# A change to a kernel

A Trainium2 kernel in Tile. Each change is traced through the code before it is run; then its result is given, and at the end why.

## The inputs

From the reference program:

~~~python
kernel_name = 'mk_macaron_d1_jaxref_r8_a52be8'
_drawn_inputs = setup_inputs
def setup_inputs(seed: int=0):
    np.random.seed(seed)
    _w = jnp.asarray
    def _L0_attn_setup():
        import jax, jax.numpy as jnp
        import numpy as np
        E = 256
        H = 3
        key = jax.random.key(seed)
        ks = jax.random.split(key, 6)
        B, N = (4, 256)
        x = jax.random.normal(ks[0], (B, N, E), dtype=jnp.float32)
        Wq = jax.random.normal(ks[1], (H, E, E), dtype=jnp.float32) * 0.02
        Wk = jax.random.normal(ks[2], (H, E, E), dtype=jnp.float32) * 0.02
        Wv = jax.random.normal(ks[3], (H, E, E), dtype=jnp.float32) * 0.02
        fc_w = jax.random.normal(ks[4], (E, E), dtype=jnp.float32) * 0.02
        fc_b = jax.random.normal(ks[5], (E,), dtype=jnp.float32) * 0.02
        return {'x': x, 'Wq': Wq, 'Wk': Wk, 'Wv': Wv, 'fc_w': fc_w, 'fc_b': fc_b}
    _L0_attn_in = _L0_attn_setup()
    def _L0_ffn_setup():
        import jax, jax.numpy as jnp
        import numpy as np
        B, S, H = (1, 128, 256)
        F = 128
        E = 16
        K = 2
        NS = 1
        ROUTE_SCALE = 1.0
        key = jax.random.key(seed)
        ks = jax.random.split(key, 8)
        def w(k, shape, fan_in):
            return jax.random.normal(k, shape, jnp.float32) * fan_in ** (-0.5)
        return {'hidden_states': jax.random.normal(ks[0], (B, S, H), jnp.float32), 'gate_w': w(ks[1], (H, E), H), 'expert_bias': jnp.zeros((E,), jnp.float32), 'shared_gate_w': w(ks[2], (H, F * NS), H), 'shared_up_w': w(ks[3], (H, F * NS), H), 'shared_down_w': w(ks[4], (F * NS, H), F * NS), 'experts_gate_up': w(ks[5], (E, H, 2 * F), H), 'experts_down': w(ks[6], (E, F, H), F)}
    _L0_ffn_in = _L0_ffn_setup()
    _d = {'L0_attn_x': _L0_attn_in['x'], 'L0_attn_Wq': _L0_attn_in['Wq'], 'L0_attn_Wk': _L0_attn_in['Wk'], 'L0_attn_Wv': _L0_attn_in['Wv'], 'L0_attn_fc_w': _L0_attn_in['fc_w'], 'L0_attn_fc_b': _L0_attn_in['fc_b'], 'L0_ffn_gate_w': _L0_ffn_in['gate_w'], 'L0_ffn_expert_bias': _L0_ffn_in['expert_bias'], 'L0_ffn_shared_gate_w': _L0_ffn_in['shared_gate_w'], 'L0_ffn_shared_up_w': _L0_ffn_in['shared_up_w'], 'L0_ffn_shared_down_w': _L0_ffn_in['shared_down_w'], 'L0_ffn_experts_gate_up': _L0_ffn_in['experts_gate_up'], 'L0_ffn_experts_down': _L0_ffn_in['experts_down']}
    _x0 = _d['L0_attn_x']
    _d['L0_attn_x'] = jax.random.normal(jax.random.fold_in(jax.random.key(seed), 1), (4, 512, 256), dtype=_x0.dtype)
    del _x0
    return _d
def setup_inputs(seed=0):
    import zlib
    import numpy as np
    out = dict(_drawn_inputs(seed))
    spreads = {'L0_ffn_expert_bias': (0.0, 0.1)}
    factors = {'L0_attn_Wq': 8.0,
     'L0_attn_Wk': 8.0,
     'L0_attn_Wv': 6.719,
     'L0_attn_fc_w': 7.094,
     'L0_attn_fc_b': 4.942}
    for name, (base, spread) in spreads.items():
        noise = np.random.default_rng([zlib.crc32(name.encode()), seed]).standard_normal(out[name].shape)
        drawn = base * np.exp(spread * noise) if base else spread * noise
        out[name] = jnp.asarray(drawn.astype(out[name].dtype))
    for name, factor in factors.items():
        out[name] = (out[name] * factor).astype(out[name].dtype)
    return out
~~~

## The kernel

This version passes the check below. Parts that the changes do not touch are left out, as marked.

~~~python
from contextlib import ExitStack
from functools import partial
import concourse.bass as bass
import concourse.tile as tile
from concourse import mybir
from concourse.bass_types import dram_disjoint_views
from concourse._compat import with_exitstack
from concourse.masks import make_identity
F32 = mybir.dt.float32
BF16 = mybir.dt.bfloat16
F16 = mybir.dt.float16
I32 = mybir.dt.int32
AF = mybir.ActivationFunctionType
ALU = mybir.AluOpType
AX = mybir.AxisListType
P = 128
@with_exitstack
def tile_macaron_block(
    ctx: ExitStack,
    tc: tile.TileContext,
    x: bass.AP,
    Wq: bass.AP,
# ... lines 23 to 34 left out
):
    nc = tc.nc
    B, N, H = x.shape
    NH = Wq.shape[0]
    NE = gate_w.shape[1]
    F = shared_gate_w.shape[1]
    NJ = N // P
    NC = H // P
    NT = B * NJ
    NK = 2
    NS = (NK * NT * P + NE * (P - 1)) // P
    T = NT * P
    W = H + 2
    NF = -(-(NK * (NT - NJ) * P - NE * (P - 1)) // P)
    NA = NK * NT + NE // 2 + 2
    DONE = [
        max(NF + NE, (NK * (b + 1) * NJ * P + NE * (P - 1)) // P) for b in range(B)
    ]
    S = T + P
    ROWS = NE * S + P
    EPS = 1e-5
    BIG = 3.0e38
    MAGIC = 12582912.0
    WARM = 16
    CEIL = 0.5 - 1.0 / (2 * P)
    assert F == P and N == 512
    const = ctx.enter_context(tc.tile_pool(name="const", bufs=1))
    weights = ctx.enter_context(tc.tile_pool(name="weights", bufs=1))
    acts = ctx.enter_context(tc.tile_pool(name="acts", bufs=1))
    small = ctx.enter_context(tc.tile_pool(name="small", bufs=4))
    route = ctx.enter_context(tc.tile_pool(name="route", bufs=1))
    work = ctx.enter_context(tc.tile_pool(name="work", bufs=2))
    att = ctx.enter_context(tc.tile_pool(name="att", bufs=2))
    dram = ctx.enter_context(tc.tile_pool(name="dram", bufs=1, space=bass.MemoryType.DRAM))
    psum = ctx.enter_context(tc.tile_pool(name="psum", bufs=3, space=bass.MemoryType.PSUM))
    eps = const.tile([P, 1], F32, tag="eps", name="eps")
    nc.vector.memset(eps, EPS)
    root = const.tile([P, 1], F32, tag="root", name="root")
    nc.scalar.activation(root, eps, AF.Sqrt)
    idle = const.tile([P, 512], BF16, tag="idle", name="idle")
    nc.vector.memset(idle, 0.0)
    nothing = psum.tile([P, 512], F32, tag="mm", name="nothing")
    for _ in range(WARM):
        nc.tensor.matmul(nothing, idle[:, 0:P], idle, start=True, stop=True)
    xs = []
    for b in range(B):
        xb = acts.tile([P, NJ, H], F32, tag=f"x{b}", name=f"x{b}")
        rows = x[b].rearrange("(p j) h -> p j h", j=NJ)
        for j in range(0, NJ, 2 if b == 0 else NJ):
            js = slice(j, j + (2 if b == 0 else NJ))
            nc.sync.dma_start(out=xb[:, js], in_=rows[:, js])
        xs.append(xb)
    def load_rows(dram, name, eng):
        t = weights.tile([P, NC, dram.shape[1]], F32, tag=name, name=name)
        eng.dma_start(out=t, in_=dram.rearrange("(c p) f -> p c f", p=P))
        return t
    wr = load_rows(gate_w, "wr", nc.scalar)
    bias_bc = const.tile([P, NE], F32, tag="bias_bc", name="bias_bc")
# ... lines 93 to 95 left out
    sd = weights.tile([P, H], F32, tag="sd", name="sd")
    nc.scalar.dma_start(out=sd, in_=shared_down_w)
    fcb_bc = const.tile([P, H], F32, tag="fcb_bc", name="fcb_bc")
    nc.sync.dma_start(out=fcb_bc, in_=fc_b.partition_broadcast(P))
    fcw = load_rows(fc_w, "fcw", nc.sync)
    watts = []
    for i, w in enumerate((Wq, Wk, Wv)):
        wi = att.tile([P, NH, NC, H], F32, tag="ex", name=f"w{i}", bufs=3)
        nc.sync.dma_start(out=wi, in_=w.rearrange("h (c p) f -> p h c f", p=P))
        watts.append(wi)
    gu = weights.tile([P, NE, NC, 2 * F], F32, tag="gu", name="gu")
    dn = weights.tile([P, NE, H], F32, tag="dn", name="dn")
# ... lines 108 to 116 left out
    ident = const.tile([P, P], F32, tag="ident", name="ident")
    make_identity(nc, ident)
    def iota(name, pattern, base, mult, dtype=F32):
        n = 1
        for _, k in pattern:
            n *= k
        t = const.tile([P, n], dtype, tag=name, name=name)
        nc.gpsimd.iota(
            t, pattern=pattern, base=base, channel_multiplier=mult,
            allow_small_or_imprecise_dtypes=True,
        )
        return t
# ... lines 129 to 134 left out
    region = const.tile([P, NE], BF16, tag="region", name="region")
    nc.gpsimd.memset(region, 0.0)
    nc.gpsimd.tensor_copy(region[0:1, :], starts[0:1, 0:NE])
    nowhere = const.tile([P, W], F32, tag="nowhere", name="nowhere")
    nc.gpsimd.memset(nowhere, 0.0)
    nc.gpsimd.memset(nowhere[:, H : H + 1], 1.0e6)
    ones = const.tile([P, P], BF16, tag="ones", name="ones")
    nc.gpsimd.memset(ones, 1.0)
    one_e = const.tile([P, B * NE], F32, tag="one_e", name="one_e")
    nc.gpsimd.memset(one_e, 1.0)
    slots = iota("slots", [[1, B * NE + 1]], 0, 0)
    expert = iota("expert", [[0, B], [1, NE]], 0, 0)
    row = iota("row", [[0, 1]], 0, 1)
    before = const.tile([P, P], BF16, tag="before", name="before")
    nc.vector.tensor_scalar(before, col, row[:, 0:1], None, ALU.is_gt)
    groups = {}
    def mark(name, ins):
        groups.setdefault(name, []).append(ins)
        return ins
    def in_turn(*names):
        for one, two in zip(names, names[1:]):
            for ins in groups[two]:
                after(ins, groups[one][-1])
    def after(ins, other):
        info = mybir.DependencyInfo(mybir.DependencyClass.NoSync, mybir.DependencyReason.DATA)
        tc.add_manual_dep(ins.ins, other.ins.name, info, reason="order")
    def apart(ins, others):
        for other in others:
            tc.declare_no_dep(ins.ins, other.ins, reason="other rows")
    normed, rooted, copied, doubled = {}, {}, {}, {}
    def moments(b, n, on_act=False):
        mv = small.tile([P, NJ, 2], F32, tag="mv", name=f"mv_{n}")
        for j in range(NJ):
            st = small.tile([P, 6], F32, tag="st", name=f"st_{n}_{j}")
            nc.vector.bn_stats(out=st, in_=xs[b][:, j, :])
            nc.vector.bn_aggr(out=mv[:, j, :], in_=st)
        std = small.tile([P, NJ], F32, tag="std", name=f"std_{n}")
        rooted[n] = nc.scalar.activation(std, mv[:, :, 1], AF.Sqrt, bias=eps)
        rstd = small.tile([P, NJ], F32, tag="rstd", name=f"rstd_{n}")
        last = nc.vector.reciprocal(rstd, std)
        off = None
        if on_act:
            off = small.tile([P, NJ], F32, tag="off", name=f"off_{n}")
            last = nc.vector.scalar_tensor_tensor(
                off, mv[:, :, 0], -1.0, rstd, ALU.mult, ALU.mult
            )
        return mv, rstd, off, last
    def layernorm_T(b, which, dispatch=False, moms=None):
        n = f"{which}_{b}"
        rows = (
            partial(att.tile, tag="y", bufs=4) if n in ("ln0_2", "ln0_3")
            else partial(work.tile, tag="xn", bufs=4)
        )
        mv, rstd, off, _ = moms or moments(b, n)
        pts = [psum.tile([P, N], F32, tag="dn", name=f"pt_{n}_{c}") for c in range(NC)]
        xn = [rows([P, NJ, W], F32, name=f"xn_{n}_{k}") for k in range(NK if dispatch else 1)]
        for j in range(NJ):
            if off is not None and n != "ln0_1":
                nc.scalar.activation(
                    xn[0][:, j, 0:H], xs[b][:, j, :], AF.Identity,
                    bias=off[:, j : j + 1], scale=rstd[:, j : j + 1],
                )
            else:
                normed[n] = nc.vector.tensor_scalar(
                    xn[0][:, j, 0:H], xs[b][:, j, :], mv[:, j, 0:1], rstd[:, j : j + 1],
                    ALU.subtract, ALU.mult,
                )
            for c in range(NC):
                mark(f"T{n}", nc.tensor.transpose(
                    pts[c][:, j * P : (j + 1) * P], xn[0][:, j, c * P : (c + 1) * P], ident
                ))
        xnT = acts.tile([P, NC, N], F32, tag=f"xnT{b}", name=f"xnT_{n}")
        ins = nc.scalar.copy(xnT[:, 0, :], pts[0])
        if off is not None or n == "ln0_0":
            ins = nc.scalar.copy(xnT[:, 1, :], pts[1])
        else:
            nc.vector.tensor_copy(xnT[:, 1, :], pts[1])
        copied[n] = ins
        if dispatch:
            doubled[n] = nc.scalar.copy(xn[1][:, :, 0:H], xn[0][:, :, 0:H])
            after(doubled[n], ins)
        return xnT, xn
    class Ffn:
        def __init__(self, which):
            self.w = which
            self.xn_d = dram.tile([ROWS, W], F32, tag=f"xn_d_{which}", name=f"xn_d_{which}")
            self.y_d = dram.tile(
                [NK * T + NS * P, H], F32, tag=f"y_d_{which}", name=f"y_d_{which}"
            )
            self.xn_v = dram_disjoint_views(self.xn_d, NK * NT + NE)
            self.y_v = dram_disjoint_views(self.y_d, NS)
            self.xnT = {}
            self.psr = psum.tile([P, 512], F32, tag="rt", name=f"psr_{which}", bufs=1)
            self.seen = route.tile([P, B + 1, NE], BF16, tag=f"seen{which}", name=f"seen_{which}")
            nc.gpsimd.memset(self.seen[:, 0, :], 0.0)
            self.fill = nc.sync.dma_start(out=self.xn_d[NE * S : ROWS, :], in_=nowhere)
            nc.sync.dma_start(out=self.y_d[NK * T : NK * T + P, :], in_=nowhere[:, 0:H])
            n = NT * NE
            self.counts = self.psr[:, n : n + B * NE]
            self.tops = self.te("tops", (B + 1) * NE)
            self.used = self.te("used", B * NE)
            nc.gpsimd.memset(self.tops[:, 0:NE], 0.0)
            nc.gpsimd.memset(self.used[:, (B - 1) * NE :], 0.0)
            self.fetched, self.ys, self.flips, self.behind, self.routed = [], [], [], None, None
            self.scatters, self.blank, self.first, self.xgs = [[] for _ in range(B)], [], [], {}
            self.xn, self.s, self.got, self.up = {}, {}, {}, {}
        def scores(self, b, moms=None):
            w = self.w
            xnT, xn = layernorm_T(b, f"ln{w}", True, moms)
            self.xnT[b], self.xn[b] = xnT, xn
            for j in range(NJ):
                t = b * NJ + j
                for c in range(NC):
                    mark(f"S{w}_{b}", nc.tensor.matmul(
                        self.psr[:, t * NE : (t + 1) * NE],
                        xnT[:, c, j * P : (j + 1) * P],
                        wr[:, c, :],
                        start=(c == 0),
                        stop=(c == NC - 1),
                    ))
        def gate(self, b):
            s = self.s[b] = small.tile(
                [P, NJ, NE], F32, tag="s", name=f"s_{self.w}_{b}", bufs=3
            )
            self.gated = nc.scalar.activation(
                s,
                self.psr[:, b * NJ * NE : (b + 1) * NJ * NE].rearrange("p (t e) -> p t e", e=NE),
                AF.Sigmoid,
            )
        def router(self, b):
            w, s, xn = self.w, self.s[b], self.xn[b]
            ts = slice(b * NJ, (b + 1) * NJ)
            def t3(name):
                return small.tile([P, NJ, NE], F32, tag=name, name=f"{name}_{w}_{b}", bufs=2)
            def tk(name):
                return small.tile([P, NK, NJ], F32, tag=name, name=f"{name}_{w}_{b}", bufs=2)
            def t2(name):
                return small.tile([P, NJ], F32, tag=name, name=f"{name}_{w}_{b}", bufs=2)
            def over_e(t):
                return t.unsqueeze(2).to_broadcast([P, NJ, NE])
            def over_t(t):
                return t.unsqueeze(1).to_broadcast([P, NJ, NE])
            def over_k(t):
                return t.unsqueeze(1).to_broadcast([P, NK, NJ, NE])
            key = t3("key")
            ones_k = small.tile([P, NK, NJ, NE], BF16, tag="one", name=f"one_{w}_{b}", bufs=2)
            nc.vector.tensor_tensor(key, s, over_t(bias_bc), ALU.add)
            for k in range(NK):
                top, first = t2(f"top{k}"), t2(f"first{k}")
                eq, one = t3(f"eq{k}"), ones_k[:, k]
                nc.vector.tensor_reduce(top, key, AX.X, ALU.max)
# ... lines 286 to 291 left out
            rank = psum.tile([P, 512], F32, tag="rk", name=f"psk_{w}_{b}", bufs=1)
            n = NJ * NE
            def count(name, out, lhs, rhs, start=False, stop=False):
                mark(f"{name}{w}_{b}", nc.tensor.matmul(out, lhs, rhs, start=start, stop=stop))
# ... lines 296 to 305 left out
            rk = small.tile([P, NK, NJ, NE], F32, tag="rk", name=f"rk_{w}_{b}", bufs=2)
# ... lines 307 to 309 left out
            pos = small.tile([P, NK, NJ], I32, tag="pos", name=f"pos_{w}_{b}", bufs=2)
            nc.vector.tensor_copy(pos, r)
            new = small.tile([P, NE], F32, tag="new", name=f"new_{w}_{b}", bufs=2)
# ... lines 313 to 316 left out
            sk4 = small.tile([P, NK, NJ, NE], F32, tag="sk4", name=f"sk4_{w}_{b}", bufs=2)
# ... lines 318 to 324 left out
            for k in range(NK):
                self.last = nc.vector.scalar_tensor_tensor(
                    xn[k][:, :, H + 1], sk[:, k, :], 0.5, rec, ALU.mult, ALU.mult
                )
                nc.gpsimd.tensor_copy(xn[k][:, :, H], place[:, k, ts])
                for j in range(NJ):
                    ins = nc.gpsimd.indirect_dma_start(
                        out=self.xn_v[k * NT + b * NJ + j],
                        out_offset=bass.IndirectOffsetOnAxis(ap=pos[:, k, j : j + 1], axis=0),
                        in_=xn[k][:, j, :], in_offset=None,
                    )
                    apart(ins, [self.fill, *self.first])
                    self.scatters[b].append(ins)
        def count(self, b0, b1):
            for b in range(b0, b1):
                mark(f"C{self.w}_{b}", nc.tensor.matmul(
                    self.counts[:, b * NE : (b + 1) * NE], ones, self.seen[:, b + 1, :],
                    start=True, stop=True,
                ))
        def ends(self):
            self.end = route.tile([P, NE], I32, tag="end", name=f"end_{self.w}")
            self.last = nc.vector.tensor_tensor(
                self.end, self.counts[:, (B - 1) * NE :], starts[:, 0:NE], ALU.add
            )
        def blanks(self, e0=0, e1=NE, eng=nc.sync, kind=mybir.EngineType.SP):
            for e in range(e0, e1):
                r = nc.values_load(
                    self.end[0:1, e : e + 1], engines=(kind,),
                    min_val=0, max_val=NE * S - P,
                    skip_runtime_bounds_check_because="counts leave room for a tile",
                )
                ins = eng.dma_start(
                    out=self.xn_v[NK * NT + e][bass.ds(r, P), :], in_=nowhere
                )
                apart(ins, [self.fill, *self.first])
                self.blank.append(ins)
        def te(self, name, n=NE, dtype=F32):
            return route.tile([P, n], dtype, tag=name, name=f"{name}_{self.w}")
        def whole(self, name, out, x, off):
            n = x.shape[1]
            a, c = (self.te(f"{name}{i}", n) for i in "ac")
            nc.vector.tensor_scalar(a, x, 1.0 / P, off, ALU.mult, ALU.add)
            nc.vector.tensor_scalar(c, a, MAGIC, None, ALU.add)
            nc.vector.tensor_scalar(out, c, -MAGIC, None, ALU.add)
        def find(self, name, n, first):
            te = self.te
            k = n.shape[1]
# ... lines 372 to 395 left out
        def early(self):
            te = self.te
            k = (B - 1) * NE
            full, low, n, first, left = (
                te(i, m) for i, m in
                (("full", NE), ("low", B * NE), ("fn", k), ("ff", k), ("left", k))
            )
            self.whole("t", self.tops[:, NE : B * NE], self.counts[:, 0:k], CEIL)
            self.whole("f", full, self.counts[:, k - NE : k], -CEIL)
            nc.vector.tensor_tensor(
                low.rearrange("p (b e) -> p b e", e=NE),
                self.tops[:, 0 : B * NE].rearrange("p (b e) -> p b e", e=NE),
                full.unsqueeze(1).to_broadcast([P, B, NE]), ALU.min,
            )
            nc.vector.tensor_tensor(n, low[:, NE:], low[:, 0:k], ALU.subtract)
            nc.vector.scalar_tensor_tensor(
                first, self.tops[:, 0:k], float(P), starts[:, 0:k], ALU.mult, ALU.add
            )
            _, less, *self.at_first = self.find("f", n, first)
            nc.vector.tensor_scalar(left, less, float(NF), 0.0, ALU.add, ALU.max)
            nc.vector.tensor_tensor(self.used[:, 0:k], left, n, ALU.min)
        def table(self):
            te = self.te
            k = B * NE
            n, at, first = te("rn", k), te("ra", k), te("rf", k)
            self.whole("n", self.tops[:, k:], self.counts[:, k - NE : k], CEIL)
            nc.vector.tensor_tensor(n, self.tops[:, NE:], self.tops[:, 0:k], ALU.subtract)
            nc.vector.tensor_tensor(n, n, self.used, ALU.subtract)
            nc.vector.tensor_tensor(at, self.tops[:, 0:k], self.used, ALU.add)
            nc.vector.scalar_tensor_tensor(first, at, float(P), starts, ALU.mult, ALU.add)
            incl, _, *self.at_rest = self.find("n", n, first)
            self.tiles = te("tiles", 1, I32)
            nc.vector.tensor_copy(self.tiles, incl[:, k - 1 : k])
        def load(self, i):
            xg = work.tile([P, W], F32, tag="xg", name=f"xg_{self.w}_{i}", bufs=10)
# ... lines 431 to 435 left out
            )
            ins = nc.sync.dma_start(out=xg, in_=self.xn_d[bass.ds(r, P), :])
            if self.fetched and i < NA:
                after(ins, self.fetched[-1])
            if i < NF:
                apart(ins, [self.fill, *self.blank, *self.scatters[B - 1]])
                self.first.append(ins)
            self.xgs[i] = xg
        def loads(self):
            for i in range(NF):
                self.load(i)
        def shared_up(self, b):
            n = f"{self.w}_{b}"
            pg = psum.tile([P, N], F32, tag="mm", name=f"pg_{n}")
            pu = psum.tile([P, N], F32, tag="mm", name=f"pu_{n}")
            for ps, wt in ((pg, sg), (pu, su)):
                for c in range(NC):
                    mark(f"U{n}", nc.tensor.matmul(
                        ps, wt[:, c, :], self.xnT[b][:, c, :], start=(c == 0), stop=(c == NC - 1)
                    ))
            g = work.tile([P, N], F32, tag="g", name=f"g_{n}")
            self.opened = nc.scalar.activation(g, pg, AF.Sigmoid)
            self.up[b] = pg, pu, g
        def shared_down(self, b, cols=P):
            n = f"{self.w}_{b}"
            pg, pu, g = self.up.pop(b)
            h = work.tile([P, N], F32, tag="h", name=f"h_{n}")
            nc.vector.tensor_tensor(g, g, pg, ALU.mult)
            self.gated_up = nc.vector.tensor_tensor(h, g, pu, ALU.mult)
            for j0 in range(0, NJ, 2):
                po = psum.tile([P, 2, H], F32, tag="dn", name=f"po_{n}_{j0}")
                for j in (j0, j0 + 1):
                    for p0 in range(0, P, cols):
                        self.shared_on_pe = mark(f"D{n}", nc.tensor.matmul(
                            po[p0 : p0 + cols, j - j0, :],
                            h[:, j * P + p0 : j * P + p0 + cols], sd, start=True, stop=True,
                        ))
                xp = xs[b][:, j0 : j0 + 2, :]
                last = nc.vector.scalar_tensor_tensor(xp, po, 0.5, xp, ALU.mult, ALU.add)
            return last
        def shared(self, b, cols=P):
            self.shared_up(b)
            return self.shared_down(b, cols)
        def experts(self, i0, i1, at=None):
            w = self.w
            def turn(i, xg):
                pt = psum.tile([P, NC, P], F32, tag="dn", name=f"pxt_{w}_{i}")
                for c in range(NC):
                    ins = nc.tensor.transpose(pt[:, c, :], xg[:, c * P : (c + 1) * P], ident)
                    if self.behind is not None:
                        after(ins, self.behind)
                xt = work.tile([P, NC, P], F32, tag="xt", name=f"xt_{w}_{i}", bufs=3)
                nc.scalar.copy(xt, pt)
                return xt
            def up(i, xt):
                eidx, k = (self.at_first[0], i) if i < NF else (self.at_rest[0], i - NF)
                e = nc.values_load(
                    eidx[k : k + 1, 0:1], engines=(mybir.EngineType.PE,),
                    min_val=0, max_val=NE - 1,
                    skip_runtime_bounds_check_because="the table is a count of experts, clamped",
                )
                pg = psum.tile([P, 2 * F], F32, tag="mm", name=f"peg_{w}_{i}")
                for c in range(NC):
                    nc.tensor.matmul(
                        pg, xt[:, c, :], gu[:, bass.ds(e, 1), c, :],
                        start=(c == 0), stop=(c == NC - 1),
                    )
                sig = work.tile([P, F], F32, tag="sig", name=f"sig_{w}_{i}")
                h = work.tile([P, F], F32, tag="eh", name=f"eh_{w}_{i}", bufs=3)
# ... lines 505 to 510 left out
            def flip(i, e, h):
                pt = psum.tile([P, P], F32, tag="dn", name=f"pht_{w}_{i}")
                nc.tensor.transpose(pt, h, ident)
                hT = work.tile([P, P], F32, tag="hT", name=f"hT_{w}_{i}", bufs=3)
                self.flips.append(nc.vector.tensor_copy(hT, pt))
                return e, hT
            def down(i, xg, e, hT):
                py = psum.tile([P, H], F32, tag="mm", name=f"pey_{w}_{i}")
# ... lines 519 to 521 left out
                y = work.tile([P, H], F32, tag="ey", name=f"ey_{w}_{i}", bufs=8)
# ... lines 523 to 530 left out
            for i in range(i0, i1 + 3):
                if i < i1:
                    if i >= NF:
                        self.load(i)
                    tos[i] = work.tile([P, 1], I32, tag="to", name=f"to_{w}_{i}", bufs=8)
# ... lines 536 to 549 left out
        def more(self):
            n = nc.values_load(
                self.tiles[0:1, 0:1], min_val=0, max_val=NS - NF,
                skip_runtime_bounds_check_because="no routing has more tiles",
            )
            with tc.If(n > NA - NF):
                self.experts(NA, NS)
        def fetch(self, b, tile, parts=1):
            self.got[b] = ygs = [tile(k) for k in range(NK)]
            for j in range(0, NJ, NJ // parts):
                for k in range(NK):
                    js, r = slice(j, j + NJ // parts), k * T + b * N
                    rows = self.y_d[r : r + N, :].rearrange("(p j) h -> p j h", j=NJ)
                    ins = nc.sync.dma_start(out=ygs[k][:, js], in_=rows[:, js])
                    apart(ins, self.ys[DONE[b] :])
                    self.fetched.append(ins)
        def fetch_y(self, b, parts=1):
            self.fetch(b, lambda k: att.tile(
                [P, NJ, H], F32, tag="y", name=f"yg_{self.w}_{b}_{k}", bufs=4
            ), parts)
        def add(self, b, js=slice(0, NJ), behind=None):
            for yg in self.got[b]:
                ins = nc.vector.tensor_tensor(xs[b][:, js], xs[b][:, js], yg[:, js], ALU.add)
                if behind is not None:
                    after(ins, behind)
        def combine(self, b):
            self.fetch_y(b)
            self.add(b)
    ffn = Ffn(0)
    m = [moments(0, "ln0_0")]
    ffn.scores(0, m[0])
    with tc.issue_after(normed["ln0_0"].ins), tc.issue_after(copied["ln0_0"].ins):
        m.append(moments(1, "ln0_1", True))
    with tc.issue_after(rooted["ln0_1"].ins):
        ffn.gate(0)
    ffn.scores(1, m[1])
    after(copied["ln0_1"], ffn.gated)
    after(doubled["ln0_0"], ffn.gated)
    with tc.issue_after(normed["ln0_1"].ins):
        ffn.router(0)
    ffn.gate(1)
    after(doubled["ln0_1"], ffn.gated)
    with tc.issue_after(ffn.last.ins):
        ffn.router(1)
    with tc.issue_after(ffn.last.ins), tc.issue_after(ffn.gated.ins):
        m.extend(moments(b, f"ln0_{b}", True) for b in (2, 3))
    A, G = [], []
    def weigh(name, h, res, lhs, rhs, by):
        t = weights.tile([P, NC, H], F32, tag=f"{name}{h}", name=f"{name}{h}")
        pw = psum.tile([P, NC, H], F32, tag="mm", name=f"pw{name}{h}")
        for ec in range(NC):
            for c in range(NC):
                mark(f"{name}{h}{ec}", nc.tensor.matmul(
                    pw[:, ec, :], lhs[:, c, ec * P : (ec + 1) * P], rhs[:, c, :],
                    start=(c == 0), stop=(c == NC - 1),
                ))
        nc.scalar.mul(t, pw, by)
        res.append(t)
    with tc.issue_after(doubled["ln0_1"].ins):
        for h in range(NH):
            weigh("A", h, A, watts[0][:, h], watts[1][:, h], float(H) ** -0.5)
        fcT = weights.tile([P, NC, H], F32, tag="fcT", name="fcT")
        for c in range(NC):
            pt = psum.tile([P, H], F32, tag="dn", name=f"ptfc_{c}")
            for o in range(NC):
                mark("fcT", nc.tensor.transpose(
                    pt[:, o * P : (o + 1) * P], fcw[:, o, c * P : (c + 1) * P], ident
                ))
            nc.scalar.copy(fcT[:, c, :], pt)
        for h in range(NH):
            weigh("G", h, G, watts[2][:, h], fcT, 1.0 / NH)
    for b in (2, 3):
        ffn.scores(b, m[b])
        with tc.issue_after(rooted["ln0_3"].ins):
            ffn.gate(b)
    ffn.shared_up(0)
    with tc.issue_after(m[3][3].ins):
        ffn.router(2)
    with tc.issue_after(ffn.last.ins):
        ffn.shared_down(0)
    with tc.issue_after(ffn.gated_up.ins):
        ffn.router(3)
    ffn.count(0, B)
    with tc.issue_after(ffn.last.ins):
        ffn.ends()
    with tc.issue_after(ffn.last.ins):
        ffn.shared(1)
    with tc.issue_after(ffn.gated_up.ins):
        ffn.early()
    with tc.issue_after(ffn.last.ins):
        done = ffn.shared(2)
    with tc.issue_after(done.ins):
        ffn.table()
    in_turn(
        "Tln0_0", "S0_0", "Tln0_1", "S0_1", "K0_0", "L0_0", "A00", "A01", "A10", "K0_1", "A11",
        "L0_1", "A20", "A21", "fcT", "G00", "G01", "G10", "G11", "G20", "G21",
        "Tln0_2", "S0_2", "Tln0_3", "S0_3", "K0_2", "L0_2", "U0_0", "K0_3", "L0_3", "C0_0",
        "C0_1", "C0_2", "C0_3", "D0_0", "U0_1", "D0_1", "U0_2", "D0_2",
    )
    ffn.blanks(0, NE // 2)
    with tc.issue_after(ffn.blank[-1].ins):
        ffn.loads()
    with tc.issue_after(ffn.first[-1].ins):
        ffn.blanks(NE // 2, NE)
    def add(f, b, j):
        return lambda: f.add(b, slice(j, j + 1), f.flips[-1])
    late = DONE[0] + 12
    ffn.experts(0, NA, {late: lambda: ffn.fetch_y(0)} | {
# ... lines 658 to 660 left out
    ffn2 = Ffn(1)
    att_xnT = {}
    att_xnT[0], _ = layernorm_T(0, "lna")
    ffn.shared(3)
    for b in range(B):
        xnT = att_xnT[b]
        fcb4 = fcb_bc.unsqueeze(1).to_broadcast([P, NJ, H])
        nc.gpsimd.tensor_tensor(xs[b], xs[b], fcb4, ALU.add)
        ys = []
        for h in range(NH):
            y = att.tile([P, NC, N], F32, tag="y", name=f"y_{b}_{h}", bufs=4)
            for fc in range(NC):
                py = psum.tile([P, N], F32, tag="mm", name=f"py_{b}_{h}_{fc}")
                for c in range(NC):
                    nc.tensor.matmul(
                        py, A[h][:, c, fc * P : (fc + 1) * P], xnT[:, c, :],
                        start=(c == 0), stop=(c == NC - 1),
                    )
                nc.vector.tensor_copy(y[:, fc, :], py)
            ys.append(y)
        es, rzs = [], []
        for h in range(NH):
            ex = att.tile([P, NJ, N], F32, tag="ex", name=f"ex_{b}_{h}", bufs=3)
            nmax = small.tile([P, NJ], F32, tag="nmax", name=f"nmax_{b}_{h}")
            z = small.tile([P, NJ], F32, tag="z", name=f"z_{b}_{h}")
            rz = small.tile([P, NJ], F32, tag="rz", name=f"rz_{b}_{h}")
            for m in range(NJ):
                pscore = psum.tile([P, N], F32, tag="mm", name=f"psc_{b}_{h}_{m}")
                for c in range(NC):
                    nc.tensor.matmul(
                        pscore, xnT[:, c, m * P : (m + 1) * P], ys[h][:, c, :],
                        start=(c == 0), stop=(c == NC - 1),
                    )
                nc.vector.tensor_reduce(
                    nmax[:, m : m + 1], pscore, AX.X, ALU.max, negate=True
                )
                nc.scalar.activation(
                    ex[:, m, :], pscore, AF.Exp,
                    bias=nmax[:, m : m + 1], accum_out=z[:, m : m + 1],
                )
            nc.vector.reciprocal(rz, z)
            es.append(ex)
            rzs.append(rz)
        if b + 1 < B:
            ffn.combine(b + 1)
            att_xnT[b + 1], _ = layernorm_T(b + 1, "lna")
        if b > 0:
            ffn2.scores(b - 1)
            ffn2.gate(b - 1)
            ffn2.router(b - 1)
            if b == B - 1:
                ffn2.count(0, B - 1)
# ... lines 713 to 715 left out
        for h in range(NH):
            v = att.tile([P, NJ, H], F32, tag="y", name=f"v_{b}_{h}", bufs=4)
            for m in range(NJ):
                pv = psum.tile([P, H], F32, tag="mm", name=f"pv_{b}_{h}_{m}")
                for c in range(NC):
                    nc.tensor.matmul(
                        pv, xnT[:, c, m * P : (m + 1) * P], G[h][:, c, :],
                        start=(c == 0), stop=(c == NC - 1),
                    )
                nc.vector.tensor_scalar(
                    v[:, m, :], pv, rzs[h][:, m : m + 1], None, ALU.mult
                )
            vs.append(v)
        for j in range(NJ):
            pa = psum.tile([P, H], F32, tag="dn", name=f"pa_{b}_{j}")
            for h in range(NH):
                for m in range(NJ):
                    nc.tensor.matmul(
                        pa, es[h][:, m, j * P : (j + 1) * P], vs[h][:, m, :],
                        start=(h == 0 and m == 0), stop=(h == NH - 1 and m == NJ - 1),
                    )
            xj = xs[b][:, j, :]
            nc.vector.tensor_tensor(xj, xj, pa, ALU.add)
    ffn2.scores(B - 1)
    ffn2.gate(B - 1)
    ffn2.router(B - 1)
    ffn2.count(B - 1, B)
    with tc.issue_after(ffn2.last.ins):
        ffn2.ends()
        ffn2.routed = ffn2.last
        ffn2.table()
    ffn2.blanks()
    ffn2.shared(0)
    def fetch2(b):
        if b < 3:
            y2 = att.tile([P, NK, NJ, H], F32, tag="ex", name=f"y2_{b}", bufs=3)
            ffn2.fetch(b, lambda k: y2[:, k])
        else:
            ffn2.fetch_y(b, 2)
    def store(b, js=slice(0, NJ)):
        after(nc.sync.dma_start(
            out=out[b].rearrange("(p j) h -> p j h", j=NJ)[:, js, :], in_=xs[b][:, js, :]
        ), ffn2.fetched[-1])
    def between():
        with tc.issue_after(ffn2.downed.ins):
            ffn2.shared(1)
        ffn2.behind = ffn2.shared_on_pe
# ... lines 763 to 775 left out
    ffn2.got[2] = [y0]
# ... lines 777 to 783 left out
_INS = [
# ... lines 785 to 788 left out
_OUTS = [((4, 512, 256), "float32")]
def kernel(**inputs):
# ... lines 791 to 797 left out
    for name in _INS:
        a = _np.ascontiguousarray(inputs[name])
        arrays[f"in_{name}_dram"] = a
        args.append(nc.dram_tensor(f"in_{name}_dram", a.shape, _mybir.dt.from_np(a.dtype), kind="ExternalInput").ap())
    for i, (shape, dtype) in enumerate(_OUTS):
        dt = _mybir.dt.from_np(_np.dtype(dtype))
        args.append(nc.dram_tensor(f"out_{i}_dram", shape, dt, kind="ExternalOutput").ap())
# ... lines 805 to 810 left out
~~~

## The check

Each version is built for the chip and then run in the instruction-level simulator with its race detector on. The run must end, and the outputs must be finite and agree with the reference within bounds. A version can fail by a data race, a semaphore race, a deadlock, NaN or inf, wrong values, a read of memory that it has not written, or a refusal by the build. The simulator fills memory that was never written with NaN and refuses most reads of bytes that still belong to an earlier tile. Tile gives a tile its slot at its first write; tiles of one tag take their slots in the order in which the code first writes them, while other ready work may be reordered; a deadlock over slots is found when the kernel is built. The race detector takes semaphore waits and drains, with what follows from them, as order. Queue order serves between TensorE's matmuls and transposes, except in the row-tile case below; on another engine it does not order a compute instruction's write after an earlier compute instruction's read, whatever the distance. It also counts as data races, when nothing orders them, two engines on one PSUM bank and 32-partition quadrant, reads included; two matmuls from different row tiles of one tiling mode into one bank and quadrant; and two Pool instructions in which different Q7 cores both read or both write the same 16 partitions, the cores being counted from each operand's start partition. A wait on an engine's compute instruction covers its earlier compute instructions. Most reads of SBUF or PSUM bytes last written under another tensor's name are refused, padding included.

## Change 1, to the kernel above

~~~diff
--- before.py
+++ after.py
@@ -55,7 +55,7 @@
     EPS = 1e-5
     BIG = 3.0e38
     MAGIC = 12582912.0
-    WARM = 16
+    WARM = {"Z0": 16, "Z1": 2, "Z2": 4, "Z3": 2}
     CEIL = 0.5 - 1.0 / (2 * P)
     assert F == P and N == 512
     const = ctx.enter_context(tc.tile_pool(name="const", bufs=1))
@@ -74,8 +74,15 @@
     idle = const.tile([P, 512], BF16, tag="idle", name="idle")
     nc.vector.memset(idle, 0.0)
     nothing = psum.tile([P, 512], F32, tag="mm", name="nothing")
-    for _ in range(WARM):
-        nc.tensor.matmul(nothing, idle[:, 0:P], idle, start=True, stop=True)
+    groups = {}
+    def mark(name, ins):
+        groups.setdefault(name, []).append(ins)
+        return ins
+    def keep_warm(name, n):
+        for _ in range(n):
+            mark(name, nc.tensor.matmul(nothing, idle[:, 0:P], idle, start=True, stop=True))
+    for name, n in WARM.items():
+        keep_warm(name, n)
     xs = []
     for b in range(B):
         xb = acts.tile([P, NJ, H], F32, tag=f"x{b}", name=f"x{b}")
@@ -147,10 +154,6 @@
     row = iota("row", [[0, 1]], 0, 1)
     before = const.tile([P, P], BF16, tag="before", name="before")
     nc.vector.tensor_scalar(before, col, row[:, 0:1], None, ALU.is_gt)
-    groups = {}
-    def mark(name, ins):
-        groups.setdefault(name, []).append(ins)
-        return ins
     def in_turn(*names):
         for one, two in zip(names, names[1:]):
             for ins in groups[two]:
@@ -161,7 +164,7 @@
     def apart(ins, others):
         for other in others:
             tc.declare_no_dep(ins.ins, other.ins, reason="other rows")
-    normed, rooted, copied, doubled = {}, {}, {}, {}
+    normed, rooted, copied = {}, {}, {}
     def moments(b, n, on_act=False):
         mv = small.tile([P, NJ, 2], F32, tag="mv", name=f"mv_{n}")
         for j in range(NJ):
@@ -169,7 +172,7 @@
             nc.vector.bn_stats(out=st, in_=xs[b][:, j, :])
             nc.vector.bn_aggr(out=mv[:, j, :], in_=st)
         std = small.tile([P, NJ], F32, tag="std", name=f"std_{n}")
-        rooted[n] = nc.scalar.activation(std, mv[:, :, 1], AF.Sqrt, bias=eps)
+        rooted[n] = mark(f"root {n}", nc.scalar.activation(std, mv[:, :, 1], AF.Sqrt, bias=eps))
         rstd = small.tile([P, NJ], F32, tag="rstd", name=f"rstd_{n}")
         last = nc.vector.reciprocal(rstd, std)
         off = None
@@ -181,19 +184,19 @@
         return mv, rstd, off, last
     def layernorm_T(b, which, dispatch=False, moms=None):
         n = f"{which}_{b}"
+        mv, rstd, off, _ = moms or moments(b, n)
+        pts = [psum.tile([P, N], F32, tag="dn", name=f"pt_{n}_{c}") for c in range(NC)]
         rows = (
             partial(att.tile, tag="y", bufs=4) if n in ("ln0_2", "ln0_3")
             else partial(work.tile, tag="xn", bufs=4)
         )
-        mv, rstd, off, _ = moms or moments(b, n)
-        pts = [psum.tile([P, N], F32, tag="dn", name=f"pt_{n}_{c}") for c in range(NC)]
         xn = [rows([P, NJ, W], F32, name=f"xn_{n}_{k}") for k in range(NK if dispatch else 1)]
         for j in range(NJ):
             if off is not None and n != "ln0_1":
-                nc.scalar.activation(
+                mark(f"norm {n}", nc.scalar.activation(
                     xn[0][:, j, 0:H], xs[b][:, j, :], AF.Identity,
                     bias=off[:, j : j + 1], scale=rstd[:, j : j + 1],
-                )
+                ))
             else:
                 normed[n] = nc.vector.tensor_scalar(
                     xn[0][:, j, 0:H], xs[b][:, j, :], mv[:, j, 0:1], rstd[:, j : j + 1],
@@ -204,15 +207,12 @@
                     pts[c][:, j * P : (j + 1) * P], xn[0][:, j, c * P : (c + 1) * P], ident
                 ))
         xnT = acts.tile([P, NC, N], F32, tag=f"xnT{b}", name=f"xnT_{n}")
-        ins = nc.scalar.copy(xnT[:, 0, :], pts[0])
+        ins = mark(f"copy {n}", nc.scalar.copy(xnT[:, 0, :], pts[0]))
         if off is not None or n == "ln0_0":
-            ins = nc.scalar.copy(xnT[:, 1, :], pts[1])
+            ins = mark(f"copy {n}", nc.scalar.copy(xnT[:, 1, :], pts[1]))
         else:
             nc.vector.tensor_copy(xnT[:, 1, :], pts[1])
         copied[n] = ins
-        if dispatch:
-            doubled[n] = nc.scalar.copy(xn[1][:, :, 0:H], xn[0][:, :, 0:H])
-            after(doubled[n], ins)
         return xnT, xn
     class Ffn:
         def __init__(self, which):
@@ -252,15 +252,18 @@
                         start=(c == 0),
                         stop=(c == NC - 1),
                     ))
+        def double(self, b):
+            a, c = self.xn[b]
+            mark(f"double {self.w}_{b}", nc.scalar.copy(c[:, :, 0:H], a[:, :, 0:H]))
         def gate(self, b):
             s = self.s[b] = small.tile(
                 [P, NJ, NE], F32, tag="s", name=f"s_{self.w}_{b}", bufs=3
             )
-            self.gated = nc.scalar.activation(
+            self.gated = mark(f"gate {self.w}_{b}", nc.scalar.activation(
                 s,
                 self.psr[:, b * NJ * NE : (b + 1) * NJ * NE].rearrange("p (t e) -> p t e", e=NE),
                 AF.Sigmoid,
-            )
+            ))
         def router(self, b):
             w, s, xn = self.w, self.s[b], self.xn[b]
             ts = slice(b * NJ, (b + 1) * NJ)
@@ -346,10 +349,10 @@
             self.last = nc.vector.tensor_tensor(
                 self.end, self.counts[:, (B - 1) * NE :], starts[:, 0:NE], ALU.add
             )
-        def blanks(self, e0=0, e1=NE, eng=nc.sync, kind=mybir.EngineType.SP):
+        def blanks(self, e0=0, e1=NE, eng=nc.sync):
             for e in range(e0, e1):
                 r = nc.values_load(
-                    self.end[0:1, e : e + 1], engines=(kind,),
+                    self.end[0:1, e : e + 1], engines=(eng.engine,),
                     min_val=0, max_val=NE * S - P,
                     skip_runtime_bounds_check_because="counts leave room for a tile",
                 )
@@ -454,14 +457,15 @@
                         ps, wt[:, c, :], self.xnT[b][:, c, :], start=(c == 0), stop=(c == NC - 1)
                     ))
             g = work.tile([P, N], F32, tag="g", name=f"g_{n}")
-            self.opened = nc.scalar.activation(g, pg, AF.Sigmoid)
+            mark(f"open {n}", nc.scalar.activation(g, pg, AF.Sigmoid))
             self.up[b] = pg, pu, g
-        def shared_down(self, b, cols=P):
-            n = f"{self.w}_{b}"
-            pg, pu, g = self.up.pop(b)
-            h = work.tile([P, N], F32, tag="h", name=f"h_{n}")
+        def shared_gate(self, b):
+            pg, pu, g = self.up[b]
+            h = self.up[b] = work.tile([P, N], F32, tag="h", name=f"h_{self.w}_{b}")
             nc.vector.tensor_tensor(g, g, pg, ALU.mult)
-            self.gated_up = nc.vector.tensor_tensor(h, g, pu, ALU.mult)
+            self.last = nc.vector.tensor_tensor(h, g, pu, ALU.mult)
+        def shared_down(self, b, cols=P, behind=None):
+            n, h = f"{self.w}_{b}", self.up.pop(b)
             for j0 in range(0, NJ, 2):
                 po = psum.tile([P, 2, H], F32, tag="dn", name=f"po_{n}_{j0}")
                 for j in (j0, j0 + 1):
@@ -472,9 +476,12 @@
                         ))
                 xp = xs[b][:, j0 : j0 + 2, :]
                 last = nc.vector.scalar_tensor_tensor(xp, po, 0.5, xp, ALU.mult, ALU.add)
+                if behind is not None:
+                    after(last, behind)
             return last
         def shared(self, b, cols=P):
             self.shared_up(b)
+            self.shared_gate(b)
             return self.shared_down(b, cols)
         def experts(self, i0, i1, at=None):
             w = self.w
@@ -578,20 +585,17 @@
     ffn = Ffn(0)
     m = [moments(0, "ln0_0")]
     ffn.scores(0, m[0])
-    with tc.issue_after(normed["ln0_0"].ins), tc.issue_after(copied["ln0_0"].ins):
+    with tc.issue_after(normed["ln0_0"].ins):
         m.append(moments(1, "ln0_1", True))
-    with tc.issue_after(rooted["ln0_1"].ins):
-        ffn.gate(0)
-    ffn.scores(1, m[1])
-    after(copied["ln0_1"], ffn.gated)
-    after(doubled["ln0_0"], ffn.gated)
+    ffn.gate(0)
+    with tc.issue_after(copied["ln0_0"].ins):
+        ffn.scores(1, m[1])
+    ffn.double(0)
+    ffn.double(1)
     with tc.issue_after(normed["ln0_1"].ins):
         ffn.router(0)
     ffn.gate(1)
-    after(doubled["ln0_1"], ffn.gated)
     with tc.issue_after(ffn.last.ins):
-        ffn.router(1)
-    with tc.issue_after(ffn.last.ins), tc.issue_after(ffn.gated.ins):
         m.extend(moments(b, f"ln0_{b}", True) for b in (2, 3))
     A, G = [], []
     def weigh(name, h, res, lhs, rhs, by):
@@ -599,58 +603,69 @@
         pw = psum.tile([P, NC, H], F32, tag="mm", name=f"pw{name}{h}")
         for ec in range(NC):
             for c in range(NC):
-                mark(f"{name}{h}{ec}", nc.tensor.matmul(
+                mark(f"{name}{h}", nc.tensor.matmul(
                     pw[:, ec, :], lhs[:, c, ec * P : (ec + 1) * P], rhs[:, c, :],
                     start=(c == 0), stop=(c == NC - 1),
                 ))
-        nc.scalar.mul(t, pw, by)
+        mark(f"by {name}{h}", nc.scalar.mul(t, pw, by))
         res.append(t)
-    with tc.issue_after(doubled["ln0_1"].ins):
-        for h in range(NH):
-            weigh("A", h, A, watts[0][:, h], watts[1][:, h], float(H) ** -0.5)
-        fcT = weights.tile([P, NC, H], F32, tag="fcT", name="fcT")
-        for c in range(NC):
-            pt = psum.tile([P, H], F32, tag="dn", name=f"ptfc_{c}")
-            for o in range(NC):
-                mark("fcT", nc.tensor.transpose(
-                    pt[:, o * P : (o + 1) * P], fcw[:, o, c * P : (c + 1) * P], ident
-                ))
-            nc.scalar.copy(fcT[:, c, :], pt)
-        for h in range(NH):
-            weigh("G", h, G, watts[2][:, h], fcT, 1.0 / NH)
-    for b in (2, 3):
-        ffn.scores(b, m[b])
-        with tc.issue_after(rooted["ln0_3"].ins):
-            ffn.gate(b)
+    def weigh_A(h):
+        weigh("A", h, A, watts[0][:, h], watts[1][:, h], float(H) ** -0.5)
+    weigh_A(0)
     ffn.shared_up(0)
     with tc.issue_after(m[3][3].ins):
+        ffn.router(1)
+    with tc.issue_after(ffn.last.ins):
+        ffn.shared_gate(0)
+    weigh_A(1)
+    ffn.scores(2, m[2])
+    ffn.gate(2)
+    weigh_A(2)
+    ffn.scores(3, m[3])
+    ffn.double(2)
+    ffn.double(3)
+    with tc.issue_after(ffn.last.ins):
         ffn.router(2)
+    ffn.gate(3)
     with tc.issue_after(ffn.last.ins):
-        ffn.shared_down(0)
-    with tc.issue_after(ffn.gated_up.ins):
         ffn.router(3)
+    fcT = weights.tile([P, NC, H], F32, tag="fcT", name="fcT")
+    for c in range(NC):
+        pt = psum.tile([P, H], F32, tag="dn", name=f"ptfc_{c}")
+        for o in range(NC):
+            mark("F", nc.tensor.transpose(
+                pt[:, o * P : (o + 1) * P], fcw[:, o, c * P : (c + 1) * P], ident
+            ))
+        mark("by F", nc.scalar.copy(fcT[:, c, :], pt))
+    for h in range(NH):
+        weigh("G", h, G, watts[2][:, h], fcT, 1.0 / NH)
     ffn.count(0, B)
     with tc.issue_after(ffn.last.ins):
         ffn.ends()
+    ffn.shared_up(1)
     with tc.issue_after(ffn.last.ins):
-        ffn.shared(1)
-    with tc.issue_after(ffn.gated_up.ins):
         ffn.early()
     with tc.issue_after(ffn.last.ins):
-        done = ffn.shared(2)
+        ffn.shared_gate(1)
+    ffn.shared_down(0, behind=ffn.last)
+    done = ffn.shared_down(1, behind=ffn.last)
     with tc.issue_after(done.ins):
         ffn.table()
     in_turn(
-        "Tln0_0", "S0_0", "Tln0_1", "S0_1", "K0_0", "L0_0", "A00", "A01", "A10", "K0_1", "A11",
-        "L0_1", "A20", "A21", "fcT", "G00", "G01", "G10", "G11", "G20", "G21",
-        "Tln0_2", "S0_2", "Tln0_3", "S0_3", "K0_2", "L0_2", "U0_0", "K0_3", "L0_3", "C0_0",
-        "C0_1", "C0_2", "C0_3", "D0_0", "U0_1", "D0_1", "U0_2", "D0_2",
+        "Z0", "Tln0_0", "Z1", "S0_0", "Tln0_1", "Z2", "K0_0", "Z3", "L0_0", "S0_1", "A0", "U0_0",
+        "K0_1", "Tln0_2", "A1", "L0_1", "S0_2", "A2", "Tln0_3", "S0_3", "F", "K0_2", "L0_2", "G0",
+        "D0_0", "G1", "K0_3", "L0_3", "C0_0", "C0_1", "C0_2", "C0_3", "G2", "U0_1", "D0_1",
+    )
+    in_turn(
+        "root ln0_0", "copy ln0_0", "root ln0_1", "gate 0_0", "copy ln0_1", "double 0_0",
+        "gate 0_1", "root ln0_2", "root ln0_3", "norm ln0_2", "double 0_1", "by A0", "open 0_0",
+        "copy ln0_2", "norm ln0_3", "by A1", "gate 0_2", "copy ln0_3", "double 0_2", "gate 0_3",
+        "by A2", "double 0_3", "by F", "by G0", "by G1", "by G2", "open 0_1",
     )
     ffn.blanks(0, NE // 2)
     with tc.issue_after(ffn.blank[-1].ins):
         ffn.loads()
-    with tc.issue_after(ffn.first[-1].ins):
-        ffn.blanks(NE // 2, NE)
+    ffn.blanks(NE // 2, NE, nc.scalar)
     def add(f, b, j):
         return lambda: f.add(b, slice(j, j + 1), f.flips[-1])
     late = DONE[0] + 12
@@ -661,7 +676,8 @@
     ffn2 = Ffn(1)
     att_xnT = {}
     att_xnT[0], _ = layernorm_T(0, "lna")
-    ffn.shared(3)
+    for b in range(B // 2, B):
+        ffn.shared(b)
     for b in range(B):
         xnT = att_xnT[b]
         fcb4 = fcb_bc.unsqueeze(1).to_broadcast([P, NJ, H])
@@ -706,6 +722,7 @@
             att_xnT[b + 1], _ = layernorm_T(b + 1, "lna")
         if b > 0:
             ffn2.scores(b - 1)
+            ffn2.double(b - 1)
             ffn2.gate(b - 1)
             ffn2.router(b - 1)
             if b == B - 1:
@@ -737,6 +754,7 @@
             xj = xs[b][:, j, :]
             nc.vector.tensor_tensor(xj, xj, pa, ALU.add)
     ffn2.scores(B - 1)
+    ffn2.double(B - 1)
     ffn2.gate(B - 1)
     ffn2.router(B - 1)
     ffn2.count(B - 1, B)
~~~

### Trace

1. The diff, in order.
   - WARM becomes four groups Z0..Z3 (16, 2, 4, 2) of matmuls into `nothing` (psum tag mm). `groups`/`mark` move up.
   - `moments`, norms, copies, gates and opens on ScalarE get marks; the `rows` choice moves below `moments`.
   - The copy into `xn[1]` moves from `layernorm_T` to `double`.
   - `blanks` takes its engine from `eng.engine`.
   - `shared_down` splits into `shared_gate` (tag h, sets `self.last`) and `shared_down(behind=)`.
   - The opening is reordered, with two `in_turn` chains (TensorE and ScalarE).
   - The second half of the blanks goes to `nc.scalar`, without `issue_after`.
   - `shared(2)` moves after the experts, beside `shared(3)`; ffn2 gets `double` calls.

2. Names in the chains: is any key missing? `root ln0_b` comes from n = `ln0_b`; `open 0_0` from n = `0_0`; `A0`, `by A0`, `F`, `by F` from the new marks. `norm ln0_2` and `norm ln0_3` exist because their moments pass `True`; `norm ln0_1` runs on VectorE and is not listed. `copy ln0_0` has two entries through `n == "ln0_0"`. K and L were keys of the old chain; their lines are partly left out (router). Every visible key exists.

3. Can the longer life of `nothing` starve mm (3 slots)? First-write order in code: nothing, pwA0, pg0, pu0, pwA1, pwA2, pwG0, pwG1, pwG2, pg1, pu1. The TensorE chain gives Z3, L0_0, S0_1, A0, U0_0, A1, A2, G0, G1, G2, U0_1: the same order.
   - `pu0` takes the slot of `nothing`, free after Z3, which precedes A0.
   - `pwA1` needs `by A0`. On ScalarE that follows `double 0_1`, `norm ln0_2`, `root ln0_3`. The roots need moments 2 and 3, issued behind `router(0)`'s last; `router(0)` needs K0_0 and L0_0, both before A0.
   - `pwA2` needs `by A1` or the release of pg0. `by A1` follows `norm ln0_3`, which needs no TensorE work later than A1.
   - G0 needs `by A2`, or `shared_gate(0)`, which follows `router(1)` and hence L0_1, earlier on TensorE.
   - pg1 and pu1 need slots that `by A2`, `by G0`, `by G1`, `by G2` free; G2 is before U0_1. No circle.

4. Can dn (3 slots) jam, since `after(last, behind)` holds the `po` reads of batch 0 until `shared_gate(1)`? Order: pt of ln0_0..ln0_3 (two each), ptfc 0 and 1, po_0_0, po_0_2, po_1_0, po_1_2.
   - Tln0_2 needs `copy ln0_1`, early on ScalarE. Tln0_3 needs `copy ln0_2`, behind `open 0_0`, whose U0_0 is earlier. F needs `copy ln0_3`, behind `gate 0_2`, whose S0_2 is earlier.
   - At D0_0 the two po tiles take two slots and stay. TensorE then runs G1, K0_3, L0_3, C, G2, U0_1, none on dn. `open 0_1` reads pg1, `shared_gate(1)` runs behind `early`, then the two adds free dn. D0_1 is after U0_1, so po_1_2 gets its slot. It ends.

5. Is there a circle through the single bank `psr` (tag rt)? Tile serializes two engines in one bank. S0_1 waits for `gate 0_0`, which needs no TensorE work later than S0_0. S0_2 waits for `gate 0_1`, which follows `double 0_0` and S0_1. S0_3 waits for `gate 0_2`, behind `by A1`; A1 precedes S0_2 on TensorE. C0_0 waits for `gate 0_3`, after S0_3. The bank is therefore also never shared at one moment by TensorE and ScalarE.

6. ScalarE's chain contains edges against code order: `double 0_1` is written before `gate(1)` and `moments(2)`, yet waits on `norm ln0_2`. Does a data edge run the other way? `norm ln0_2` reads xs[2], `off`, `rstd`, and writes tag y, still unused. Its moments wait on `router(0)`'s last, which touches `xn` of batch 0; `double 0_0`, the only possible predecessor there, is placed before `root ln0_2`. `router(1)` may wait for `double 0_1`, but it comes after m[3]. The earlier version's `after(doubled["ln0_0"], ffn.gated)` is also an edge against code order, so such an edge can be expressed; acyclicity rests on the edges traced here.

7. First-write order of tags xn and y. xn: ln0_0_0, ln0_1_0, then `double(0)`, `double(1)`: four tiles, four slots. y: `norm ln0_2`, `norm ln0_3`, `double 0_2`, `double 0_3`: again four, in the chain's order. In ffn2 `double` follows `scores` directly, before any other xn tile. Scatter reads `xn[k][:, j, :]`: columns 0:H from `double` for k = 1, H from GpSimd, H+1 from VectorE. All are written under that name before the scatter in code order, so Tile makes the waits.

8. VectorE chain: router(0), moments 2/3, router(1), shared_gate(0), router(2), router(3), ends, early, shared_gate(1), adds, table. `shared_gate(0)` overwrites `ffn.last`, so `router(2)` queues behind it; it needs `open 0_0`, long done. K0_2 is after F on TensorE; F needs `copy ln0_3` only. `by F` sits behind `double 0_3`, and G0 comes after L0_2, so nothing that router(2) needs waits on G0. Whether `early` resets `last` is not visible (find is partly left out); either value is an earlier VectorE instruction.

9. Blanks on ScalarE: is `_loads_` against blank writes a race? `apart(ins, [self.fill, *self.first])` removes the dependence on the first NF loads. Blank e writes P rows from `end[e]`, above all counted rows of expert e; the first loads take only full tiles counted from batches 0..2, below `end`. S = T + P leaves room, so expert regions stay apart. Loads with i >= NF keep their dependence on blanks, whichever queue issued them. The Trainium skill states that SP and ACT DMAs are both HWDGE on the same engines, with order only by completion semaphores; Tile places those waits for undeclared pairs. ScalarE reads `end` from SBUF, which it may. Engine attribute: `eng.engine` replaces a hard-coded SP for the same default.

10. `shared(2)` moved: it reads `xnT[2]` (tag xnT2), rewritten only by `layernorm_T(2, "lna")` in loop trip b = 1, later in code. xs[2] receives its add before `combine(2)`. `att_xnT[0]` rewrites xnT0, whose reader U0_0 is long past. Removed names `opened`, `gated_up`, `doubled` have no printed use left; lines in kernel and experts are partly left out.

11. Space and PSUM: no tile is enlarged; banks stay 3 + 3 + 1 + 1 = 8. `nothing` is written only by TensorE.

12. Weighing: slot circles were the main danger, and each closes in steps 3 to 6. The riskiest new access is the ScalarE-queued blanks beside the undeclared first loads; the rows above `end[e]` close it. What remains is a hidden use of a removed name or an unseen order in the router. The forecast is a pass.

Verdict before the run: it passes the check (chance of passing: 82 in 100).

### Result

The version passed the check.

## Why change 1 passed

A near version deadlocked:

~~~text
DeadlockException: Deadlock detected!
Tile tops_1_2555 (needed by I-2557, InstMemset from kernel.py::240) is waiting for a slot of tag 'tops' of pool 'route' (bufs=1); all of that tag's slots are held by tops_0_189.
Tile used_1_2556 (needed by I-2558, InstMemset from kernel.py::241) is waiting for a slot of tag 'used' of pool 'route' (bufs=1); all of that tag's slots are held by used_0_190.
If the tiles on a line above must be live at the same time, raise bufs= for their tag or give some of them another tag.
  line 818, in kernel: with _tile.TileContext(nc) as tc:
~~~

From that version to this one (the hunks that bear on the fault; 3 others are left out):

~~~diff
--- before.py
+++ after.py
@@ -214,8 +214,4 @@
             nc.vector.tensor_copy(xnT[:, 1, :], pts[1])
         copied[n] = ins
-        if dispatch:
-            after(mark(
-                f"double {n}", nc.scalar.copy(xn[1][:, :, 0:H], xn[0][:, :, 0:H])
-            ), ins)
         return xnT, xn
     class Ffn:
@@ -257,4 +253,7 @@
                         stop=(c == NC - 1),
                     ))
+        def double(self, b):
+            a, c = self.xn[b]
+            mark(f"double {self.w}_{b}", nc.scalar.copy(c[:, :, 0:H], a[:, :, 0:H]))
         def gate(self, b):
             s = self.s[b] = small.tile(
@@ -592,4 +591,6 @@
     with tc.issue_after(copied["ln0_0"].ins):
         ffn.scores(1, m[1])
+    ffn.double(0)
+    ffn.double(1)
     with tc.issue_after(normed["ln0_1"].ins):
         ffn.router(0)
@@ -620,8 +621,10 @@
     ffn.scores(2, m[2])
     ffn.gate(2)
+    weigh_A(2)
+    ffn.scores(3, m[3])
+    ffn.double(2)
+    ffn.double(3)
     with tc.issue_after(ffn.last.ins):
         ffn.router(2)
-    weigh_A(2)
-    ffn.scores(3, m[3])
     ffn.gate(3)
     with tc.issue_after(ffn.last.ins):
@@ -655,8 +658,8 @@
     )
     in_turn(
-        "root ln0_0", "copy ln0_0", "root ln0_1", "gate 0_0", "copy ln0_1", "double ln0_0",
-        "gate 0_1", "root ln0_2", "root ln0_3", "norm ln0_2", "double ln0_1", "by A0", "open 0_0",
-        "copy ln0_2", "norm ln0_3", "by A1", "gate 0_2", "copy ln0_3", "double ln0_2", "gate 0_3",
-        "by A2", "double ln0_3", "by F", "by G0", "by G1", "by G2", "open 0_1",
+        "root ln0_0", "copy ln0_0", "root ln0_1", "gate 0_0", "copy ln0_1", "double 0_0",
+        "gate 0_1", "root ln0_2", "root ln0_3", "norm ln0_2", "double 0_1", "by A0", "open 0_0",
+        "copy ln0_2", "norm ln0_3", "by A1", "gate 0_2", "copy ln0_3", "double 0_2", "gate 0_3",
+        "by A2", "double 0_3", "by F", "by G0", "by G1", "by G2", "open 0_1",
     )
     ffn.blanks(0, NE // 2)
~~~

The delicate place is the first-write order of tags `xn` and `y` against the ScalarE chain. Both tags have four slots, so space does not decide. The deciding rule, from the check's text, is that tiles of one tag are first written in code order.

In the near version `double` stood inside `layernorm_T`, so `xn[1]` of one batch was written in code before `xn[0]` of the next. The chain asked for the opposite. For `xn`: "copy ln0_1" stands before "double ln0_0", and that copy needs the transposes of the `normed` write of batch 1, whose tile comes after the doubled one of batch 0. For `y`: "norm ln0_3" stands before "double ln0_2", while tag order wants the double first. Each is a circle.

In the passing version `ffn.double(0)` follows `ffn.scores(1, m[1])`, and `ffn.double(2)` follows `ffn.scores(3, m[3])`, so tag order and chain agree. `weigh_A(2)` and `scores(3)` moved ahead of `router(2)`, so the doubles still precede the router that scatters their rows.

The message names neither tag. Likely `tops_0` and `used_0` were still held because their readers in `early` and `table` stood behind the circle, so the memsets of `Ffn(1)` are only where it surfaced. Moving `rows` below `moments` is inert, since a slot comes at the first write.

On a chip. No chip run of this version is shown, and a pass in the simulator leaves that open.

The trace in hindsight. The forecast was right. Step 7 decided it: its order for `y`, "in the chain's order", is what the near version breaks. For `xn` it listed a correct order but did not set it against "copy ln0_1" before "double 0_0", the other circle.

Two steps are false. Step 10 says that tag `xnT2` is "rewritten only by `layernorm_T(2, "lna")`"; `ffn2.scores(2)` also rewrites it through `layernorm_T`, later still, so the step's conclusion stands. Step 12 says "each closes in steps 3 to 6"; the circles over `xn` and `y`, the ones in the near version's lines, close in step 7. Step 12 also names the ScalarE blanks as the riskiest access, while the near version failed elsewhere.

The counts in steps 3, 4, 7 and 11 recount correctly. Steps 2, 8 and 10 touched left-out lines; the pass settles the chain's keys and the removed names.

To carry over. When a change adds a manual order on an engine, list the first writes of each pool tag in code order and check that no added edge, directly or through data, asks for a later tile of that tag before an earlier one, even when slots suffice.
